# A change to a kernel

A Trainium2 kernel in raw Bass. Each change is traced through the code before it is run; then its result is given, and at the end why.

## The kernel

This version passes the check below. Parts that the changes do not touch are left out, as marked.

~~~python
from contextlib import ExitStack
import concourse.bass as bass
from concourse import mybir
import numpy as np
ALU = mybir.AluOpType
ACT = mybir.ActivationFunctionType
AX = mybir.AxisListType.X
F32 = mybir.dt.float32
I32 = mybir.dt.int32
P = 128
NODES = 6250
EDGES = 206250
CS, CV, H, AS, AV, NB = 64, 32, 4, 16, 8, 16
V3 = 3 * CV
C = CS + V3
BLOCKS = -(-NODES // P)
SUPER = -(-EDGES // 512) + (-(-EDGES // 512)) % 2
STEPS = SUPER + BLOCKS - 1
SCANG = -(-SUPER * 4 // P)
SCANT = SCANG * P
WY = 224
BIG = 1.5e38
FAR = 1 << 20
EPS = 1e-5
STEPS += STEPS % 2
# ... lines 26 to 33 stand in the diff
    ("l2s", 96, 64), ("l2v", 96, 32),
]
PLACE, PACKW = {}, 0
for _name, _rows, _cols in PACK:
# ... lines 38 to 62 stand in the diff
def gnn(nc, io):
    tab_src = nc.dram_tensor("tab_src", [BLOCKS * P, C], F32).ap()
# ... lines 65 to 67 left out
    with ExitStack() as top:
        pack = top.enter_context(nc.sbuf_tensor("pack_sb", [P, PACKW], F32))
# ... lines 70 to 73 left out
        yy = top.enter_context(nc.sbuf_tensor("yy", [P, 4 * SUPER], F32))
        psum = top.enter_context(nc.psum_tensor("psum", [P, 8, 512], F32))
        banks = [psum[:, i, :] for i in range(8)]
        g = dict(psum=psum, pack=pack, nodes=nodes, block128=block128, step_s=step_s, step_b=step_b, banks=banks, yy=yy,
                 tab_src=tab_src, tab_dst=tab_dst, tab_conv=tab_conv, h_dram=h_dram, io=io)
        def w(name):
            rows, at, cols = PLACE[name]
            return pack[0:rows, at:at + cols]
# ... lines 82 to 85 left out
            g["alpha"] = mid.enter_context(nc.sbuf_tensor("alpha", [P, SCANT, H], F32))
# ... lines 87 to 95 left out
def constants(nc, g):
    w, io, pack = g["w"], g["io"], g["pack"]
    scaled = [("m1_0", "k1_0", None), ("m1_1", "k1_1", None), ("m2_0", "k2_0", "r2_0"), ("m2_1", "k2_1", "r2_1"),
              ("m2_2", "k2_2", "r2_2")]
    plain = [("ts1", CS ** -0.5), ("tv1", CV ** -0.5),
             ("l2s", (CS + CV) ** -0.5 / 10.0), ("l2v", (CS + CV) ** -0.5 / 10.0)]
    with ExitStack() as ctx:
        sdst = ctx.enter_context(nc.sbuf_tensor("sdst", [P, 4], I32))
# ... lines 104 to 109 left out
        dotw = ctx.enter_context(nc.sbuf_tensor("dotw", [P, CS], F32))
        dots = ctx.enter_context(nc.sbuf_tensor("dots", [P, H], F32))
# ... lines 112 to 115 left out
        summed = ctx.enter_context(nc.semaphore("const_summed"))
        with nc.Block() as block:
# ... lines 118 to 124 left out
            def _(dve):
                links = [0]
                def link(ins):
                    links[0] += 1
                    ins.then_inc(chain, 1)
                    dve.wait_ge(chain, links[0])
# ... lines 131 to 135 left out
                    ins = dve.tensor_scalar(begun[:, c, :], w("count"), start2[:, c:c + 1], None, ALU.is_ge)
                link(ins)
                for name, const, factor in scaled:
                    if factor:
                        ins = dve.tensor_scalar(w(name), w(name), w(const), w(factor), ALU.mult, ALU.mult)
                    else:
# ... lines 142 to 157 stand in the diff
                link(dve.tensor_copy(s_f[:, :], g["banks"][0][:, 0:STEPS]))
                link(dve.tensor_tensor(b_f[:, :], w("count"), s_f[:, :], ALU.subtract))
# ... lines 160 to 169 left out
def node_tables(nc, g, tag, values, ts, tv, scales, outputs, base):
    w, banks = g["w"], g["banks"]
    with ExitStack() as ctx:
        def sb(name, shape):
            return ctx.enter_context(nc.sbuf_tensor(f"{tag}_{name}", shape, F32))
        def sem(name):
            return ctx.enter_context(nc.semaphore(f"{tag}_{name}"))
        width = outputs[0].shape[1]
        turn = width - CS
# ... lines 179 to 181 left out
        picked, turned, kept, mapped, summed, added = (sem(x) for x in ("picked", "turned", "kept", "mapped", "summed", "added"))
# ... lines 183 to 242 left out
                def body(t):
                    sp.wait_ge(summed, t.n + 1)
                    for o, table in enumerate(outputs):
                        sp.dma_start(table.rearrange("(b p) c -> b p c", p=P)[bass.ds(t.n, 1), :, :].rearrange("a p c -> (a p) c"),
                                     out[t.slot][:, o, :]).then_inc(stored[t.slot], 16)
# ... lines 248 to 266 left out
                def link(ins):
                    links[0] += 1
                    ins.then_inc(chain, 1)
                    dve.wait_ge(chain, links[0])
# ... lines 271 to 298 left out
def attention_edges(nc, g):
    w, psum, banks, io = g["w"], g["psum"], g["banks"], g["io"]
    with ExitStack() as ctx:
        def sb(name, shape, dt=F32):
# ... lines 303 to 342 stand in the diff
        minus = banks[7][:, 0:384].rearrange("p (k x c) -> p k x c", k=4, x=3)
# ... lines 344 to 350 stand in the diff
            return min(x, count * SUPER) if isinstance(x, int) else x
        with nc.Block() as block:
            @block.sync
            def _(sp):
                def body(m):
                    t = m + 4
                    if t.inside(SUPER):
# ... lines 358 to 395 stand in the diff
                dve.memset(g["alpha"][:, 4 * SUPER:SCANT, :], 0.0).then_inc(filled, 1)
                dve.wait_ge(filled, 1)
# ... lines 398 to 400 left out
                def body(m):
                    t = m
                    if t.inside(SUPER):
                        v = comps(msg[:, :, CS:C])
                        dve.wait_ge(summed, t.n + 1)
                        dve.wait_ge(ya_done, t.n + 1)
# ... lines 407 to 413 stand in the diff
                    if t.inside(SUPER):
# ... lines 415 to 421 stand in the diff
                    if t.inside(SUPER):
                        dve.wait_ge(outer_done, t.n + 1)
                        wait(dve, first_done, t.n)
                        dve.tensor_tensor(cross[:, :, 2::-2, :], plus[:, :, 0:2, :], minus[:, :, 1:3, :], ALU.subtract)
# ... lines 426 to 434 stand in the diff
                            .then_inc(spread, 1)
# ... lines 436 to 442 stand in the diff
                        dve.tensor_tensor(out[:, :, 0:384 - P].rearrange("p k (a c) -> p k a c", c=CS)[:, :, 0:4:3, :],
                                          b_w[:, :, 0:P].rearrange("p k (a c) -> p k a c", a=2),
# ... lines 445 to 453 left out
                    if t.inside(SUPER):
                        here = gated[t.slot4]
                        dve.wait_ge(gate_done, t.n + 1)
                        dve.wait_ge(yb_done, t.n + 1)
                        wait(dve, rest_done, t.n)
                        dve.wait_ge(cross_done, last(t.n + 3, 1))
# ... lines 460 to 477 stand in the diff
                        wait(dve, first_done, t.n)
                        wait(dve, outer_done, t.n)
                        dve.tensor_tensor(msg[:, :, :], gsrc[t.slot4][:, :, :], gdst[t.slot4][:, :, :], ALU.add).then_inc(summed, 1)
                    t = m + -2
                    if t.inside(SUPER):
# ... lines 483 to 493 stand in the diff
                        dve.wait_ge(yc_done, t.n + 1)
                        wait(dve, values_done, t.n)
                        dve.tensor_tensor(comps(path2[:, :, :]),
                                          values[t.slot][:, :, V3:P].unsqueeze(2).to_broadcast(three),
                                          yc.unsqueeze(3).to_broadcast(three), ALU.mult).then_inc(path2_done, 1)
# ... lines 499 to 506 stand in the diff
                        dve.tensor_tensor(hout[t.slot4][:, :, CS:C], path2[:, :, :], values[t.slot][:, :, 0:V3], ALU.add)\
                            .then_inc(values_done, 1)
# ... lines 509 to 521 stand in the diff
                    lo, rows = P * b, V3 if b == 2 else P
                    for k in range(4):
                        ins = pe.transpose(b_t[b % 2][0:rows, P * k:P * k + P], first[t.slot][:, k, lo:lo + rows], w("ident"))
                    ins.then_inc(pe_turned, 1)
                def turn2(t, b):
                    for k in range(4):
                        if b < 2:
                            what = second[t.slot][:, k, P * b:P * b + P]
                        else:
                            what = gated[t.slot4][:, k, 8:12, :].rearrange("p b c -> p (b c)")
                        ins = pe.transpose(b_t[(b + 1) % 2][:, P * k:P * k + P], what, w("ident"))
                    ins.then_inc(pe_turned2, 1)
                def maps(t, half):
# ... lines 535 to 543 stand in the diff
                    for i in range(2):
                        e = slice(P * (2 * half + i), P * (2 * half + i) + P)
# ... lines 546 to 549 left out
                def body(m):
# ... lines 551 to 565 stand in the diff
                    if t.inside(SUPER):
                        values_of(t, 1)
                    t = m + -1
                    if t.inside(SUPER):
                        pe.wait_ge(kept, 3 * t.n + 3)
# ... lines 571 to 577 stand in the diff
                    t = m + 1
                    if t.inside(SUPER):
# ... lines 580 to 606 stand in the diff
                    act.activation(first_t[b][0:rows, :], b_t[b % 2][0:rows, :], ACT.Copy).then_inc(kept, 1)
                def keep2(t, b):
                    act.wait_ge(pe_turned2, 3 * t.n + b + 1)
                    act.activation(second_t[b][:, :], b_t[(b + 1) % 2][:, :], ACT.Copy).then_inc(kept2, 1)
                def keep_values(t, half):
                    ks = slice(2 * half, 2 * half + 2)
                    act.wait_ge(pe_values, 2 * t.n + half + 1)
                    act.activation(values[t.slot][:, ks, :], b_h[:, :, 0:P], ACT.Copy)
                    act.activation(hout[t.slot4][:, ks, 0:CS], b_h[:, :, P:192], ACT.Copy).then_inc(values_kept, 1)
                def body(m):
# ... lines 617 to 624 stand in the diff
                        wait(act, stored[t.slot4], 16 * t.quarter)
# ... lines 626 to 631 stand in the diff
                        keep_values(t, 1)
# ... lines 633 to 665 stand in the diff
        def sb(name, shape, dt=F32):
            return ctx.enter_context(nc.sbuf_tensor(f"sm_{name}", shape, dt))
        def sem(name):
            return ctx.enter_context(nc.semaphore(f"sm_{name}"))
        logit = sb("logit", [P, H, SCANT])
# ... lines 671 to 678 left out
        first = sb("first", [P, 2, H])
        loaded, turned, kept, chain, ended, swapped, carried, returned, shifted, exped, back, back_kept = (
            sem(x) for x in ("loaded", "turned", "kept", "chain", "ended", "swapped", "carried", "returned",
                             "shifted", "exped", "back", "back_kept"))
# ... lines 683 to 724 left out
                def link(ins):
                    links[0] += 1
                    ins.then_inc(chain, 1)
                    dve.wait_ge(chain, links[0])
# ... lines 729 to 757 left out
    for sem, value in free:
        wait(sp, sem, value)
    for out, src, sem in loads:
        sp.dma_start(out, src[bass.ds(s, 1)].rearrange("a p c -> (a p) c")).then_inc(sem, 16)
def attention_aggregate(nc, g):
    w, banks, io, agg = g["w"], g["banks"], g["io"], g["agg"]
    W = C + H
    with ExitStack() as ctx:
        def sb(name, shape, dt=F32):
            return ctx.enter_context(nc.sbuf_tensor(f"ag_{name}", shape, dt))
        def sem(name):
            return ctx.enter_context(nc.semaphore(f"ag_{name}"))
        idx = [sb(f"idx{u}", [P, 8], I32) for u in range(8)]
        val = [sb(f"val{u}", [P, 4, C]) for u in range(8)]
# ... lines 772 to 775 left out
        nodes_in, zeroed, hot_done, weighted, ex_done, summed, added = (sem(x) for x in (
            "nodes_in", "zeroed", "hot_done", "weighted", "ex_done", "summed", "added"))
# ... lines 778 to 782 left out
                def body(t):
                    step_loads(sp, t, g["step_s"], ((weighted, t.n - 7), (hot_done, t.n - 7)),
                               ((idx[t.slot8][:, :], io["eidx"], loaded[t.slot8]),
                                (val[t.slot8][:, :, :].rearrange("p k c -> p (k c)"), g["h_dram"], loaded[t.slot8])))
# ... lines 787 to 806 left out
                def body(t):
                    s = act.value_load(g["step_s"][0:1, bass.ds(t.n, 1)], min_val=0, max_val=SUPER - 1)
                    ex = g["alpha"][:, bass.ds(4 * s, 4), :]
                    wait(act, weighted, t.n - 3)
                    wait(act, summed, t.n - 3)
                    act.activation(wide[t.slot4][:, :, :].rearrange("p k (x h) -> p k x h", h=H),
                                   ex.unsqueeze(2).to_broadcast([P, 4, 3, H]), ACT.Copy)
                    act.activation(exval[t.slot4][:, :, C:W], ex, ACT.Copy).then_inc(ex_done, 1)
# ... lines 815 to 839 left out
                def body(t):
                    pe.wait_ge(hot_done, t.n + 1)
                    pe.wait_ge(weighted, t.n + 1)
                    pe.wait_ge(ex_done, t.n + 1)
                    wait(pe, added, t.n - 3)
                    for k in range(4):
                        ins = pe.matmul(banks[t.slot4][:, 0:W], hot[t.slot4][:, k, :], exval[t.slot4][:, k, :],
                                        start=(k == 0), stop=(k == 3))
                    ins.then_inc(summed, 1)
                loop(pe, body, 0, STEPS, STEPS)
def node_update(nc, g, tag, columns, pick, chunks, base, factor):
    w, banks = g["w"], g["banks"]
# ... lines 852 to 854 left out
        picked, turned, kept, mapped, added = (ctx.enter_context(nc.semaphore(f"{tag}_{x}")) for x in (
            "picked", "turned", "kept", "mapped", "added"))
# ... lines 857 to 861 left out
                def body(m):
                    t = m + 1
                    if t.inside(BLOCKS):
                        wait(dve, turned, t.n - 1)
                        pick(dve, row[t.slot], t.n).then_inc(picked, 1)
                    t = m
                    if t.inside(BLOCKS):
                        there = base[:, bass.ds(t.n, 1), :].rearrange("p a c -> p (a c)")
                        dve.wait_ge(mapped, t.n + 1)
                        dve.scalar_tensor_tensor(there, there, factor, b_o[t.slot][:, 0:C], ALU.mult, ALU.add).then_inc(added, 1)
# ... lines 872 to 893 left out
                def body(t):
                    act.wait_ge(turned, t.n + 1)
                    wait(act, mapped, t.n - 1)
                    act.activation(feat[t.slot][0:tall, :, :].rearrange("p i q -> p (i q)"), b_t[t.slot][0:tall, 0:P * len(chunks)],
                                   ACT.Copy).then_inc(kept, 1)
# ... lines 899 to 925 left out
    w, psum, banks, io, agg = g["w"], g["psum"], g["banks"], g["io"], g["agg"]
    WW = 224
    with ExitStack() as ctx:
        def sb(name, shape, dt=F32):
            return ctx.enter_context(nc.sbuf_tensor(f"ce_{name}", shape, dt))
        def sem(name):
            return ctx.enter_context(nc.semaphore(f"ce_{name}"))
        idx_ring = sb("idx", [P, 8, 8], I32)
        idx = [idx_ring[:, u] for u in range(8)]
# ... lines 935 to 943 left out
        diag, plus = sb("diag", [P, 4, 3, CV]), sb("plus", [P, 4, 3, CV])
        cross, dot = sb("cross", [P, 4, 3, CV]), sb("dot", [P, 4, CV])
        loaded, gathered = ([sem(f"{x}{u}") for u in range(8)] for x in ("loaded", "gathered"))
        may_gather, zeroed, raw_done, outer_done, cross_done, plain_done, turned_y, dot_done, prod_done = (sem(x) for x in (
            "may_gather", "zeroed", "raw_done", "outer_done", "cross_done", "plain_done", "turned_y", "dot_done", "prod_done"))
        scaled, weights, summed, added = (sem(x) for x in ("scaled", "weights", "summed", "added"))
        b_w = [psum[:, 2 * u:2 * u + 2, :].rearrange("p b (k c) -> p (b k) c", k=2)[:, :, 0:WW] for u in range(2)]
        b_a = [banks[4 + u][:, 0:384] for u in range(2)]
        minus = banks[6][:, 0:384].rearrange("p (k x c) -> p k x c", k=4, x=3)
        yp = [banks[6][:, 384 + 24 * u:408 + 24 * u].rearrange("p (k j) -> p k j", k=4) for u in range(2)]
        iota = banks[7][:, 0:P]
        def comps(x):
            return x.rearrange("p k (x c) -> p k x c", c=CV)
# ... lines 957 to 959 left out
                def body(t):
                    step_loads(sp, t, g["step_s"], ((scaled, t.n - 7), (weights, t.n - 7), (plain_done, t.n - 7)),
                               ((idx[t.slot8][:, :], io["eidx"], loaded[t.slot8]),
                                (y[t.slot8][:, :, :].rearrange("p k j -> p (k j)"), io["ey6"], loaded[t.slot8]),
                                (query[t.slot8][:, :], io["query"], loaded[t.slot8])))
# ... lines 965 to 967 left out
                def body(t):
                    pool.wait_ge(loaded[t.slot8], 48 * (t.eighth + 1))
                    wait(pool, outer_done, t.n - 7)
                    pool.sem_inc(may_gather, 1)
                    for k in range(4):
                        pool.indirect_dma_start(node[t.slot8][:, k, :], None, g["tab_conv"],
                                                bass.IndirectOffsetOnAxis(ap=idx[t.slot8][:, k:k + 1], axis=0))\
                            .then_inc(gathered[t.slot8], 16)
# ... lines 976 to 1074 left out
def conv_output(nc, g):
# ... lines 1076 to 1081 left out
    with nc.semaphore("out_stored") as stored:
# ... lines 1083 to 1089 left out
def lay_pack(i):
    W = {name: np.zeros((rows, cols), np.float32) for name, rows, cols in PACK}
    L0 = {k[7:]: np.asarray(v) for k, v in i.items() if k.startswith("L0_gnn_")}
# ... lines 1093 to 1097 left out
    W["sidx"][:] = np.arange(4 * P).reshape(4, P).T
    W["ts0"][:, :CS], W["ts0"][:, CS:] = L0["Ws_src"], L0["Ws_dst"]
# ... lines 1100 to 1116 stand in the diff
    W["m2_2"][0:32, 64:96], W["m2_2"][64:96, 64:96] = Wvv[0:32], Wvv[32:64]
    W["m2_2"][32:64, 0:32], W["m2_2"][96:128, 32:64] = Wvv[96:128], Wvv[96:128]
# ... lines 1119 to 1125 left out
    for x in range(3):
        r, place = slice(CV * x, CV * x + CV), CV * ((x + 2) % 3)
# ... lines 1128 to 1138 left out
    for name, (rows, at, cols) in PLACE.items():
        out[0:rows, at:at + cols] = W[name].reshape(rows, cols)
    return out
def lay_inputs(i):
# ... lines 1143 to 1149 left out
    eidx = both.transpose(0, 3, 1, 2).reshape(SUPER, P, 8)
    far = np.array([FAR], dst.dtype)
    sdst = np.concatenate([far, dst[512::512], np.repeat(far, 512 - SUPER)]).reshape(4, P).T
    no = np.array([-1], dst.dtype)
# ... lines 1154 to 1161 stand in the diff
    right = np.concatenate([y0, np.ones_like(rbf)], 2).reshape(SUPER, 64, 256)
# ... lines 1163 to 1169 stand in the diff
    import numpy as _np
# ... lines 1171 to 1174 left out
    arrays, io = {}, {}
    for name, a in lay_inputs(inputs).items():
        a = _np.ascontiguousarray(a)
        arrays[f"in_{name}"] = a
        io[name] = nc.dram_tensor(f"in_{name}", a.shape, _mybir.dt.from_np(a.dtype), kind="ExternalInput").ap()
    io["out"] = nc.dram_tensor("out_nodes", (P, BLOCKS, C), F32, kind="ExternalOutput").ap()
# ... lines 1181 to 1185 left out
~~~

## The check

Each version is built for the chip and then run in the instruction-level simulator with its race detector on. The run must end, and the outputs must be finite and agree with the reference within bounds. A version can fail by a data race, a semaphore race, a deadlock, NaN or inf, wrong values, a read of memory that it has not written, or a refusal by the build. The simulator fills memory that was never written with NaN and refuses most reads of bytes that still belong to an earlier tile. The race detector takes semaphore waits and drains, with what follows from them, as order. Queue order serves between TensorE's matmuls and transposes, except in the row-tile case below; on another engine it does not order a compute instruction's write after an earlier compute instruction's read, whatever the distance. It also counts as data races, when nothing orders them, two engines on one PSUM bank and 32-partition quadrant, reads included; two matmuls from different row tiles of one tiling mode into one bank and quadrant; and two Pool instructions in which different Q7 cores both read or both write the same 16 partitions, the cores being counted from each operand's start partition. A wait on an engine's compute instruction covers its earlier compute instructions. Most reads of SBUF or PSUM bytes last written under another tensor's name are refused, padding included.

## Change 1, to the kernel above

~~~diff
--- before.py
+++ after.py
@@ -26,8 +26,8 @@
 PACK = [
     ("ident", 128, 128), ("ones", 128, 128), ("iota", 128, 128), ("count", 128, STEPS), ("sidx", 128, 4),
     ("ts0", 64, 128), ("tv0", 96, 192), ("gamma_s", 64, 1), ("beta_s", 64, 1), ("gamma_v", 96, 1),
-    ("wy", 128, WY), ("m1_0", 128, 196), ("m1_1", 128, 96), ("m1_2", 96, 96), ("val_t", 64, 128),
-    ("wg", 64, 32), ("adot", 128, 64), ("m2_0", 128, 96), ("m2_1", 128, 96), ("m2_2", 128, 96),
+    ("wy", 64, WY), ("m1_0", 128, 200), ("m1_1", 128, 96), ("m1_2", 96, 96), ("val_t", 64, 128),
+    ("wg", 64, 32), ("adot", 128, 72), ("m2_0", 128, 96), ("m2_1", 128, 96), ("m2_2", 128, 96),
     ("r2_0", 128, 1), ("r2_1", 128, 1), ("r2_2", 128, 1), ("k1_0", 128, 1), ("k1_1", 128, 1),
     ("k2_0", 128, 1), ("k2_1", 128, 1), ("k2_2", 128, 1), ("wps", 64, 64), ("wpv", 96, 96),
     ("ts1", 64, 128), ("tv1", 96, 192), ("tp", 128, 224),
@@ -38,25 +38,25 @@
     PLACE[_name] = (_rows, PACKW, _cols)
     PACKW += _cols
 class At:
-    def __init__(self, n, eighth, slot8):
-        self.n, self.eighth, self.slot8 = n, eighth, slot8
-        self.quarter, self.slot4 = 2 * eighth + slot8 // 4, slot8 % 4
-        self.half, self.slot = 4 * eighth + slot8 // 2, slot8 % 2
-        self.pair, self.odd = slot8 // 2, slot8 % 2
+    def __init__(self, n, turn, place, size):
+        self.n, self.turn, self.place, self.size = n, turn, place, size
+        self.quarter, self.slot4 = turn * (size // 4) + place // 4, place % 4
+        self.half, self.slot = turn * (size // 2) + place // 2, place % 2
+        self.eighth, self.slot8 = turn, place
     def __add__(self, d):
-        return At(self.n + d, self.eighth + (self.slot8 + d) // 8, (self.slot8 + d) % 8)
+        return At(self.n + d, self.turn + (self.place + d) // self.size, (self.place + d) % self.size, self.size)
     def inside(self, count):
         return not isinstance(self.n, int) or 0 <= self.n < count
-def loop(eng, body, first, last, count):
+def loop(eng, body, first, last, count, size=8):
     lo = 8
-    hi = (count - 8) // 8 * 8
+    hi = (count - 8) // size * size
     for m in range(first, lo):
-        body(At(m, m // 8, m % 8))
-    with eng.Fori(lo // 8, hi // 8) as i:
-        for u in range(8):
-            body(At(8 * i + u, i, u))
+        body(At(m, m // size, m % size, size))
+    with eng.Fori(lo // size, hi // size) as i:
+        for u in range(size):
+            body(At(size * i + u, i, u, size))
     for m in range(hi, last):
-        body(At(m, m // 8, m % 8))
+        body(At(m, m // size, m % size, size))
 def wait(eng, sem, value):
     if not isinstance(value, int) or value > 0:
         eng.wait_ge(sem, value)
@@ -142,16 +142,20 @@
                         ins = dve.tensor_scalar(w(name), w(name), w(const), None, ALU.mult)
                 for name, const in plain:
                     ins = dve.tensor_scalar(w(name), w(name), const, None, ALU.mult)
-                link(dve.tensor_scalar(w("adot"), w("adot"), 0.8, None, ALU.mult))
+                dots_of = w("adot").rearrange("p (h a) -> p h a", a=18)[:, :, 0:AS]
+                link(dve.tensor_scalar(dots_of, dots_of, 0.8, None, ALU.mult))
                 at = PLACE["tp"][1]
                 for a, b, const in ((128, 160, 2 ** -0.5), (160, 192, 0.5), (192, 224, 3 ** -0.5)):
                     ins = dve.tensor_scalar(pack[:, at + a:at + b], pack[:, at + a:at + b], const, None, ALU.mult)
                 link(ins)
                 dve.wait_ge(summed, 1)
-                dve.tensor_scalar(w("m1_0")[:, 128:160], g["banks"][1][:, 0:32], w("k1_0"), None, ALU.mult)
-                link(dve.tensor_tensor(dotw[:, :], w("m1_0")[:, 0:CS], w("adot"), ALU.mult))
+                dve.tensor_scalar(w("m1_0")[:, 136:168], g["banks"][1][:, 0:32], w("k1_0"), None, ALU.mult)
+                heads = w("m1_0")[:, 0:72].rearrange("p (h a) -> p h a", a=18)
+                link(dve.tensor_tensor(dotw[:, :].rearrange("p (h a) -> p h a", a=AS), heads[:, :, 0:AS], dots_of, ALU.mult))
                 link(dve.tensor_reduce(dots[:, :], dotw[:, :].rearrange("p (h a) -> p h a", a=AS), AX, ALU.add))
-                link(dve.tensor_scalar(w("m1_0")[:, 160:164], dots[:, :], 0.25, None, ALU.mult))
+                for at, const in ((AS, 0.25), (AS + 1, -0.25)):
+                    ins = dve.tensor_scalar(heads[:, :, at], dots[:, :], const, None, ALU.mult)
+                link(ins)
                 yy4 = yraw[:, :, :]
                 link(dve.tensor_tensor(ysq[:, :, :], yy4[:, :, 1:4], yy4[:, :, 1:4], ALU.mult))
                 link(dve.tensor_reduce(g["yy"][:, :], ysq[:, :, :], AX, ALU.add))
@@ -303,40 +307,41 @@
             return ctx.enter_context(nc.sbuf_tensor(f"ae_{name}", shape, dt))
         def sem(name):
             return ctx.enter_context(nc.semaphore(f"ae_{name}"))
-        idx = [sb(f"idx{u}", [P, 2, 8], I32) for u in range(4)]
-        y_pair = [sb(f"y{u}", [P, 2, 4, 6]) for u in range(4)]
-        y = [y_pair[u // 2][:, u % 2, :, :] for u in range(8)]
+        idx = [sb(f"idx{u}", [P, 8], I32) for u in range(4)]
+        y_early = [sb(f"y_early{u}", [P, 4, 6]) for u in range(4)]
+        y_late = [sb(f"y_late{u}", [P, 4, 6]) for u in range(4)]
+        yy = [sb(f"yy{u}", [P, 4]) for u in range(2)]
         gsrc = [sb(f"gsrc{u}", [P, 4, C]) for u in range(4)]
         gdst = [sb(f"gdst{u}", [P, 4, C]) for u in range(4)]
-        rin_both = [sb(f"rin{u}", [P, 512]) for u in range(2)]
-        rin = [rin_both[u // 2][64 * (u % 2):64 * (u % 2) + 64, :] for u in range(4)]
-        rbfy_both = sb("rbfy", [P, 256])
-        rbfy = [rbfy_both[64 * u:64 * u + 64, :] for u in range(2)]
+        rin = [sb(f"rin{u}", [64, 512]) for u in range(4)]
+        rbfy = [sb(f"rbfy{u}", [64, 256]) for u in range(2)]
         msg = sb("msg", [P, 4, C])
-        diag, plus = sb("diag", [P, 4, 4, CV]), sb("plus", [P, 4, 3, CV])
+        diag, plus = sb("diag", [P, 4, 3, CV]), sb("plus", [P, 4, 3, CV])
         cross, dot = sb("cross", [P, 4, 3, CV]), sb("dot", [P, 4, CV])
         first = [sb(f"first{u}", [P, 4, 352]) for u in range(2)]
-        mapped = [sb(f"mapped{u}", [P, 4, 196]) for u in range(2)]
+        mapped = [sb(f"mapped{u}", [P, 4, 200]) for u in range(2)]
         spare = g["nodes"][:, :, :].rearrange("p b c -> p (b c)")
         gated = [spare[:, 1664 * u:1664 * u + 1664].rearrange("p (k b c) -> p k b c", k=4, c=CV) for u in range(4)]
         second = [sb(f"second{u}", [P, 4, 256]) for u in range(2)]
-        scored, logit = sb("scored", [P, 4, CS]), sb("logit", [P, 16])
+        scored, bent = sb("scored", [P, 4, 72]), sb("bent", [P, 4, CV])
+        logit = [sb(f"logit{u}", [P, 16]) for u in range(2)]
         path2 = sb("path2", [P, 4, V3])
         values = [sb(f"values{u}", [P, 4, P]) for u in range(2)]
         hout = [sb(f"hout{u}", [P, 4, C]) for u in range(4)]
         first_t = [sb(f"first_t{b}", [P, 512]) for b in range(3)]
         second_t = [sb(f"second_t{b}", [P, 512]) for b in range(3)]
-        idx_in, y_in, rin_in, gathered = ([sem(f"{x}{u}") for u in range(4)] for x in ("idx_in", "y_in", "rin_in", "gathered"))
+        idx_in, early_in, late_in, rin_in, gathered = ([sem(f"{x}{u}") for u in range(4)] for x in (
+            "idx_in", "early_in", "late_in", "rin_in", "gathered"))
         stored = [sem(f"stored{u}") for u in range(4)]
         filled, may_gather = sem("filled"), sem("may_gather")
         ya_done, yb_done, yc_done, summed, spread, outer_done, cross_done, dot_done, first_done = (sem(x) for x in (
             "ya_done", "yb_done", "yc_done", "summed", "spread", "outer_done", "cross_done", "dot_done", "first_done"))
-        gate_done, outer2_done, rest_done, scored_done, logit_done, alpha_done, path2_done, values_done = (sem(x) for x in (
-            "gate_done", "outer2_done", "rest_done", "scored_done", "logit_done", "alpha_done", "path2_done", "values_done"))
+        gate_done, outer2_done, bent_done, rest_done, scored_done, logit_done, path2_done, values_done = (sem(x) for x in (
+            "gate_done", "outer2_done", "bent_done", "rest_done", "scored_done", "logit_done", "path2_done", "values_done"))
         pe_weights, pe_turned, pe_mapped, pe_turned2, pe_values = (sem(x) for x in (
             "pe_weights", "pe_turned", "pe_mapped", "pe_turned2", "pe_values"))
-        kept, mapped_kept, scaled, kept2, values_kept = (sem(x) for x in (
-            "kept", "mapped_kept", "scaled", "kept2", "values_kept"))
+        kept, mapped_kept, scaled, kept2, values_kept, yy_kept, logit_kept = (sem(x) for x in (
+            "kept", "mapped_kept", "scaled", "kept2", "values_kept", "yy_kept", "logit_kept"))
         b_w = psum[:, 0:2, :].rearrange("p b (k c) -> p (b k) c", c=256)[:, :, 0:WY]
         b_t, b_m = banks[2:4], psum[:, 4:6, :]
         b_h = banks[6].rearrange("p (k c) -> p k c", c=256)
@@ -344,7 +349,7 @@
         ya = banks[7][:, 384:404].rearrange("p (k j) -> p k j", k=4)
         yb = banks[7][:, 404:424].rearrange("p (k j) -> p k j", k=4)
         yc = banks[7][:, 424:436].rearrange("p (k j) -> p k j", k=4)
-        adot = banks[7][:, 436:436 + CS]
+        adot = banks[7][:, 436:508]
         def comps(x):
             return x.rearrange("p k (x c) -> p k x c", c=CV)
         def last(x, count):
@@ -358,38 +363,42 @@
                         wait(sp, spread, t.n - 3)
                         sp.dma_start(rin[t.slot4][:, :], io["rin"][t.n]).then_inc(rin_in[t.slot4], 16)
                     t = m + 6
-                    if t.inside(SUPER) and t.odd == 0:
-                        wait(sp, summed, t.n - 6)
-                        sp.dma_start(idx[t.pair][:, :, :], io["eidx2"][t.half].rearrange("p (a c) -> p a c", a=2))\
-                            .then_inc(idx_in[t.pair], 16)
+                    if t.inside(SUPER):
+                        wait(sp, gathered[t.slot4], 128 * t.quarter)
+                        sp.dma_start(idx[t.slot4][:, :], io["eidx"][t.n]).then_inc(idx_in[t.slot4], 16)
                     t = m + 2
-                    if t.inside(SUPER) and t.odd == 0:
-                        wait(sp, yc_done, t.n - 6)
-                        wait(sp, scaled, t.n - 6)
-                        sp.dma_start(y_pair[t.pair][:, :, :, :].rearrange("p a k j -> p (a k j)"), io["ey2"][t.half])\
-                            .then_inc(y_in[t.pair], 16)
+                    if t.inside(SUPER):
+                        wait(sp, yb_done, t.n - 3)
+                        sp.dma_start(y_early[t.slot4][:, :, :].rearrange("p k j -> p (k j)"), io["ey6"][t.n])\
+                            .then_inc(early_in[t.slot4], 16)
+                    t = m + -1
+                    if t.inside(SUPER):
+                        wait(sp, yc_done, t.n - 3)
+                        wait(sp, scaled, t.n - 3)
+                        sp.dma_start(y_late[t.slot4][:, :, :].rearrange("p k j -> p (k j)"), io["ey6"][t.n])\
+                            .then_inc(late_in[t.slot4], 16)
                     t = m + -5
                     if t.inside(SUPER):
                         sp.wait_ge(values_done, t.n + 1)
                         sp.dma_start(g["h_dram"][t.n].rearrange("p (k c) -> p k c", k=4), hout[t.slot4][:, :, :])\
                             .then_inc(stored[t.slot4], 16)
-                loop(sp, body, -6, SUPER + 5, SUPER)
+                loop(sp, body, -6, SUPER + 5, SUPER, 4)
                 for u in range(4):
                     sp.wait_ge(stored[u], 16 * (SUPER // 4))
             @block.gpsimd
             def _(pool):
                 def body(t):
-                    pool.wait_ge(idx_in[t.pair], 16 * (t.eighth + 1))
+                    pool.wait_ge(idx_in[t.slot4], 16 * (t.quarter + 1))
                     wait(pool, summed, t.n - 3)
                     pool.sem_inc(may_gather, 1)
                     for k in range(4):
                         pool.indirect_dma_start(gsrc[t.slot4][:, k, :], None, g["tab_src"],
-                                                bass.IndirectOffsetOnAxis(ap=idx[t.pair][:, t.odd, k:k + 1], axis=0))\
+                                                bass.IndirectOffsetOnAxis(ap=idx[t.slot4][:, k:k + 1], axis=0))\
                             .then_inc(gathered[t.slot4], 16)
                         pool.indirect_dma_start(gdst[t.slot4][:, k, :], None, g["tab_dst"],
-                                                bass.IndirectOffsetOnAxis(ap=idx[t.pair][:, t.odd, 4 + k:5 + k], axis=0))\
+                                                bass.IndirectOffsetOnAxis(ap=idx[t.slot4][:, 4 + k:5 + k], axis=0))\
                             .then_inc(gathered[t.slot4], 16)
-                loop(pool, body, 0, SUPER, SUPER)
+                loop(pool, body, 0, SUPER, SUPER, 4)
             @block.vector
             def _(dve):
                 dve.tensor_copy(adot, w("adot"))
@@ -407,7 +416,7 @@
                         wait(dve, cross_done, t.n)
                         wait(dve, dot_done, t.n)
                         wait(dve, rest_done, t.n - 2)
-                        for d, out in enumerate((diag[:, :, 0:3, :], plus[:, :, :, :], minus)):
+                        for d, out in enumerate((diag[:, :, :, :], plus[:, :, :, :], minus)):
                             ins = dve.tensor_tensor(out, v, cyclic(ya, d), ALU.mult)
                         ins.then_inc(outer_done, 1)
                     t = m + -2
@@ -415,7 +424,7 @@
                         dve.wait_ge(mapped_kept, 2 * t.n + 2)
                         wait(dve, scaled, t.n - 3)
                         wait(dve, outer2_done, t.n - 3)
-                        dve.tensor_tensor(gated[t.slot4][:, :, 0:8:2, :], comps(mapped[t.slot][:, :, 68:196]),
+                        dve.tensor_tensor(gated[t.slot4][:, :, 0:8:2, :], comps(mapped[t.slot][:, :, 72:200]),
                                           gated[t.slot4][:, :, 12:13, :].to_broadcast([P, 4, 4, CV]), ALU.mult)\
                             .then_inc(gate_done, 1)
                     t = m
@@ -426,9 +435,9 @@
                         dve.tensor_tensor(cross[:, :, 1, :], plus[:, :, 2, :], minus[:, :, 0, :], ALU.subtract).then_inc(cross_done, 1)
                     t = m + 1
                     if t.inside(SUPER):
-                        dve.wait_ge(y_in[t.pair], 16 * (t.eighth + 1))
+                        dve.wait_ge(early_in[t.slot4], 16 * (t.quarter + 1))
                         wait(dve, outer_done, t.n)
-                        dve.tensor_copy(ya, y[t.slot8][:, :, 1:6]).then_inc(ya_done, 1)
+                        dve.tensor_copy(ya, y_early[t.slot4][:, :, 1:6]).then_inc(ya_done, 1)
                         dve.wait_ge(rin_in[t.slot4], 16 * (t.quarter + 1))
                         wait(dve, pe_weights, t.n - 1)
                         dve.tensor_tensor(rbfy[t.slot][:, :], rin[t.slot4][:, 0:256], rin[t.slot4][:, 256:512], ALU.mult)\
@@ -436,7 +445,8 @@
                     t = m
                     if t.inside(SUPER):
                         out = first[t.slot]
-                        dve.tensor_reduce(dot[:, :, :], diag[:, :, 0:3, :].rearrange("p k x c -> p k c x"), AX, ALU.add)\
+                        wait(dve, bent_done, t.n - 2)
+                        dve.tensor_reduce(dot[:, :, :], diag[:, :, :, :].rearrange("p k x c -> p k c x"), AX, ALU.add)\
                             .then_inc(dot_done, 1)
                         dve.wait_ge(pe_weights, t.n + 1)
                         wait(dve, pe_turned, 3 * t.n - 3)
@@ -460,18 +470,20 @@
                         dve.wait_ge(dot_done, last(t.n + 3, 1))
                         for d, out in enumerate((diag[:, :, 0:3, :], plus[:, :, :, :], minus)):
                             dve.tensor_tensor(out, here[:, :, 0:6:2, :], cyclic(yb, d), ALU.mult)
-                        dve.tensor_tensor(diag[:, :, 3, :], here[:, :, 6, :],
-                                          g["yy"][:, bass.ds(4 * t.n, 4)].unsqueeze(2).to_broadcast([P, 4, CV]), ALU.mult)\
-                            .then_inc(outer2_done, 1)
+                        dve.wait_ge(yy_kept, t.n + 1)
+                        wait(dve, bent_done, t.n)
+                        dve.tensor_tensor(bent[:, :, :], here[:, :, 6, :], yy[t.slot][:, :].unsqueeze(2).to_broadcast([P, 4, CV]),
+                                          ALU.mult).then_inc(outer2_done, 1)
                     t = m + -1
                     if t.inside(SUPER):
-                        dve.wait_ge(y_in[t.pair], 16 * (t.eighth + 1))
+                        dve.wait_ge(early_in[t.slot4], 16 * (t.quarter + 1))
                         wait(dve, outer2_done, t.n)
-                        dve.tensor_copy(yb, y[t.slot8][:, :, 1:6]).then_inc(yb_done, 1)
+                        dve.tensor_copy(yb, y_early[t.slot4][:, :, 1:6]).then_inc(yb_done, 1)
                     t = m + -4
                     if t.inside(SUPER):
+                        dve.wait_ge(late_in[t.slot4], 16 * (t.quarter + 1))
                         wait(dve, path2_done, t.n)
-                        dve.tensor_copy(yc, y[t.slot8][:, :, 2:5]).then_inc(yc_done, 1)
+                        dve.tensor_copy(yc, y_late[t.slot4][:, :, 2:5]).then_inc(yc_done, 1)
                     t = m + 1
                     if t.inside(SUPER):
                         dve.wait_ge(gathered[t.slot4], 128 * (t.quarter + 1))
@@ -483,11 +495,11 @@
                         rest = second[t.slot]
                         dve.wait_ge(outer2_done, t.n + 1)
                         wait(dve, pe_turned2, 3 * t.n - 3)
+                        dve.wait_ge(first_done, last(t.n + 3, 1))
                         dve.tensor_tensor(gated[t.slot4][:, :, 9:12:2, :], plus[:, :, 0:2, :], minus[:, :, 1:3, :],
                                           ALU.subtract)
                         dve.tensor_tensor(rest[:, :, 0:CV], plus[:, :, 2, :], minus[:, :, 0, :], ALU.subtract)
-                        dve.tensor_reduce(rest[:, :, 224:256], diag[:, :, :, :].rearrange("p k x c -> p k c x"), AX, ALU.add)\
-                            .then_inc(rest_done, 1)
+                        dve.tensor_reduce(dot[:, :, :], diag[:, :, :, :].rearrange("p k x c -> p k c x"), AX, ALU.add).then_inc(rest_done, 1)
                     t = m + -4
                     if t.inside(SUPER):
                         dve.wait_ge(values_kept, 2 * t.n + 2)
@@ -499,8 +511,10 @@
                     t = m + -2
                     if t.inside(SUPER):
                         wait(dve, logit_done, t.n)
-                        dve.tensor_tensor(scored[:, :, :], mapped[t.slot][:, :, 0:CS], adot.unsqueeze(1).to_broadcast([P, 4, CS]),
+                        dve.tensor_tensor(scored[:, :, :], mapped[t.slot][:, :, 0:72], adot.unsqueeze(1).to_broadcast([P, 4, 72]),
                                           ALU.mult).then_inc(scored_done, 1)
+                        dve.wait_ge(rest_done, t.n + 1)
+                        dve.tensor_tensor(second[t.slot][:, :, 224:256], dot[:, :, :], bent[:, :, :], ALU.add).then_inc(bent_done, 1)
                     t = m + -4
                     if t.inside(SUPER):
                         dve.wait_ge(path2_done, t.n + 1)
@@ -509,13 +523,10 @@
                     t = m + -2
                     if t.inside(SUPER):
                         dve.wait_ge(scored_done, t.n + 1)
-                        wait(dve, alpha_done, t.n)
-                        dve.tensor_reduce(logit[:, :], scored[:, :, :].rearrange("p k (h a) -> p (k h) a", a=AS), AX, ALU.add)\
+                        wait(dve, logit_kept, t.n - 1)
+                        dve.tensor_reduce(logit[t.slot][:, :], scored[:, :, :].rearrange("p k (h a) -> p (k h) a", a=18), AX, ALU.add)\
                             .then_inc(logit_done, 1)
-                        dve.wait_ge(logit_done, t.n + 1)
-                        dve.tensor_tensor(g["alpha"][:, bass.ds(4 * t.n, 4), :], mapped[t.slot][:, :, CS:68],
-                                          logit[:, :].rearrange("p (k h) -> p k h", h=H), ALU.add).then_inc(alpha_done, 1)
-                loop(dve, body, -1, SUPER + 4, SUPER)
+                loop(dve, body, -1, SUPER + 4, SUPER, 4)
             @block.tensor
             def _(pe):
                 def turn(t, b):
@@ -535,9 +546,9 @@
                     wait(pe, mapped_kept, 2 * t.n + half)
                     for i in range(2):
                         e = slice(P * (2 * half + i), P * (2 * half + i) + P)
-                        pe.matmul(b_m[:, i, 0:196], first_t[0][:, e], w("m1_0"), start=True, stop=False)
-                        pe.matmul(b_m[:, i, 196:292], first_t[1][:, e], w("m1_1"), start=False, stop=False)
-                        ins = pe.matmul(b_m[:, i, 164:260], first_t[2][0:V3, e], w("m1_2"), start=False, stop=True)
+                        pe.matmul(b_m[:, i, 0:200], first_t[0][:, e], w("m1_0"), start=True, stop=False)
+                        pe.matmul(b_m[:, i, 200:296], first_t[1][:, e], w("m1_1"), start=False, stop=False)
+                        ins = pe.matmul(b_m[:, i, 168:264], first_t[2][0:V3, e], w("m1_2"), start=False, stop=True)
                     ins.then_inc(pe_mapped, 1)
                 def values_of(t, half):
                     wait(pe, values_kept, 2 * t.n + half)
@@ -551,15 +562,16 @@
                     t = m + -1
                     if t.inside(SUPER):
                         pe.wait_ge(first_done, t.n + 1)
-                        for b in range(2):
-                            wait(pe, kept2, 3 * t.n - 7 + b)
-                            turn(t, b)
+                        wait(pe, kept2, 3 * t.n - 7)
+                        turn(t, 0)
                     t = m + -4
                     if t.inside(SUPER):
                         pe.wait_ge(kept2, 3 * t.n + 3)
                         values_of(t, 0)
                     t = m + -1
                     if t.inside(SUPER):
+                        wait(pe, kept2, 3 * t.n - 6)
+                        turn(t, 1)
                         pe.wait_ge(kept, 3 * t.n + 1)
                         turn(t, 2)
                     t = m + -4
@@ -571,7 +583,7 @@
                         maps(t, 0)
                     t = m + -3
                     if t.inside(SUPER):
-                        pe.wait_ge(rest_done, t.n + 1)
+                        pe.wait_ge(bent_done, t.n + 1)
                         pe.wait_ge(scaled, t.n + 1)
                         pe.wait_ge(kept, last(3 * t.n + 8, 3))
                         turn2(t, 0)
@@ -580,27 +592,29 @@
                         pe.wait_ge(spread, t.n + 1)
                         wait(pe, first_done, t.n)
                         for k in (0, 2, 1, 3):
-                            q, e = 64 * t.slot + 32 * (k // 2), P * (k % 2)
-                            ins = pe.matmul(b_w[:, k, :], rbfy_both[q:q + 32, e:e + P], w("wy")[q:q + 32, :], start=True, stop=True)
+                            q, e = 32 * (k // 2), P * (k % 2)
+                            ins = pe.matmul(b_w[:, k, :], rbfy[t.slot][q:q + 32, e:e + P], w("wy")[q:q + 32, :], start=True, stop=True)
                         ins.then_inc(pe_weights, 1)
+                    t = m + -3
+                    if t.inside(SUPER):
+                        pe.wait_ge(kept, last(3 * t.n + 9, 3))
+                        turn2(t, 1)
                     t = m + -1
                     if t.inside(SUPER):
                         maps(t, 1)
                     t = m + -3
                     if t.inside(SUPER):
-                        pe.wait_ge(kept, last(3 * t.n + 9, 3))
-                        turn2(t, 1)
                         pe.wait_ge(kept2, 3 * t.n + 1)
                         turn2(t, 2)
-                loop(pe, body, -1, SUPER + 4, SUPER)
+                loop(pe, body, -1, SUPER + 4, SUPER, 4)
             @block.scalar
             def _(act):
                 def keep_maps(t, half):
                     ks = slice(2 * half, 2 * half + 2)
                     act.wait_ge(pe_mapped, 2 * t.n + half + 1)
-                    act.activation(mapped[t.slot][:, ks, 0:CS], b_m[:, :, 0:CS], ACT.Relu)
-                    act.activation(gated[t.slot4][:, ks, 8:13:2, :], comps(b_m[:, :, CS:160]), ACT.Sigmoid)
-                    act.activation(mapped[t.slot][:, ks, CS:196], b_m[:, :, 160:292], ACT.Copy).then_inc(mapped_kept, 1)
+                    act.activation(mapped[t.slot][:, ks, 0:72], b_m[:, :, 0:72], ACT.Relu)
+                    act.activation(gated[t.slot4][:, ks, 8:13:2, :], comps(b_m[:, :, 72:168]), ACT.Sigmoid)
+                    act.activation(mapped[t.slot][:, ks, 72:200], b_m[:, :, 168:296], ACT.Copy).then_inc(mapped_kept, 1)
                 def keep1(t, b):
                     rows = V3 if b == 2 else P
                     act.wait_ge(pe_turned, 3 * t.n + b + 1)
@@ -617,8 +631,7 @@
                     t = m + -1
                     if t.inside(SUPER):
                         wait(act, pe_mapped, 2 * t.n)
-                        for b in range(2):
-                            keep1(t, b)
+                        keep1(t, 0)
                     t = m + -4
                     if t.inside(SUPER):
                         wait(act, values_done, t.n - 1)
@@ -626,6 +639,7 @@
                         keep_values(t, 0)
                     t = m + -1
                     if t.inside(SUPER):
+                        keep1(t, 1)
                         keep1(t, 2)
                     t = m + -4
                     if t.inside(SUPER):
@@ -633,33 +647,39 @@
                     t = m + -1
                     if t.inside(SUPER):
                         wait(act, gate_done, t.n - 1)
-                        wait(act, alpha_done, t.n - 1)
+                        wait(act, logit_done, t.n - 1)
                         wait(act, pe_turned2, 3 * t.n - 9)
                         keep_maps(t, 0)
                     t = m + -3
                     if t.inside(SUPER):
                         wait(act, pe_values, 2 * t.n)
                         keep2(t, 0)
+                        act.wait_ge(logit_done, t.n + 1)
+                        act.activation(g["alpha"][:, bass.ds(4 * t.n, 4), :].rearrange("p k h -> p (k h)"), logit[t.slot][:, :], ACT.Copy)\
+                            .then_inc(logit_kept, 1)
                     t = m + -1
                     if t.inside(SUPER):
-                        keep_maps(t, 1)
+                        wait(act, outer2_done, t.n - 1)
+                        act.activation(yy[t.slot][:, :], g["yy"][:, bass.ds(4 * t.n, 4)], ACT.Copy).then_inc(yy_kept, 1)
                     t = m + -3
                     if t.inside(SUPER):
                         keep2(t, 1)
                     t = m + -2
                     if t.inside(SUPER):
                         act.wait_ge(gate_done, t.n + 1)
-                        act.wait_ge(y_in[t.pair], 16 * (t.eighth + 1))
+                        act.wait_ge(late_in[t.slot4], 16 * (t.quarter + 1))
                         wait(act, pe_turned2, 3 * t.n - 3)
                         for k in range(4):
                             ins = act.activation(second[t.slot][:, k, 32:224].rearrange("p (b c) -> p b c", c=CV), gated[t.slot4][:, k, 0:12:2, :],
-                                                 ACT.Identity,
-                                                 scale=y[t.slot8][:, k, 0:1])
+                                                 ACT.Identity, scale=y_late[t.slot4][:, k, 0:1])
                         ins.then_inc(scaled, 1)
                     t = m + -3
                     if t.inside(SUPER):
                         keep2(t, 2)
-                loop(act, body, 0, SUPER + 4, SUPER)
+                    t = m + -1
+                    if t.inside(SUPER):
+                        keep_maps(t, 1)
+                loop(act, body, 0, SUPER + 4, SUPER, 4)
 def segment_softmax(nc, g):
     w, banks, io, alpha = g["w"], g["banks"], g["io"], g["alpha"]
     with ExitStack() as ctx:
@@ -1100,17 +1120,19 @@
     W["ts1"][:, :CS], W["ts1"][:, CS:] = L1["lin1_w0"], L1["si_w0"]
     rbf = L0["W_rbf"]
     ss, sv, vs, vv0, vv1 = rbf[:, :64], rbf[:, 64:128], rbf[:, 128:160], rbf[:, 160:192], rbf[:, 192:224]
-    for lo in (0, 32, 64, 96):
+    for lo in (0, 32):
         W["wy"][lo:lo + 16, 0:64], W["wy"][lo:lo + 16, 192:224] = ss, vs
         W["wy"][lo + 16:lo + 32, 64:128], W["wy"][lo + 16:lo + 32, 128:160], W["wy"][lo + 16:lo + 32, 160:192] = sv, vv0, vv1
     for name in ("gamma_s", "beta_s"):
         W[name][:, 0] = L0[name]
     val, vval = L0["Ws_val"], L0["Wv_val"]
-    W["m1_0"][0:96, 0:64], W["m1_0"][0:96, 64:128], W["m1_0"][96:128, 164:196] = L0["W_alpha"], val, vval[96:128]
+    W["m1_0"][0:96, 72:136], W["m1_0"][96:128, 168:200] = val, vval[96:128]
+    for h in range(H):
+        W["m1_0"][0:96, 18 * h:18 * h + AS] = L0["W_alpha"][:, AS * h:AS * h + AS]
+        W["adot"][:, 18 * h:18 * h + AS], W["adot"][:, 18 * h + AS], W["adot"][:, 18 * h + AS + 1] = L0["alpha_dot"][0, h], 1, -1
     W["m1_1"][0:32, 0:32], W["m1_1"][32:64, 32:64], W["m1_1"][64:128, 64:96] = vval[96:128], vval[96:128], vval[0:64]
     W["val_t"][:, 0:96] = val.T
     W["wg"][:] = L0["Wg"]
-    W["adot"][:] = L0["alpha_dot"].reshape(1, 64)
     Wsv, Wvv = L0["Ws_vlin"], L0["Wv_vlin"]
     W["m2_0"][0:32, 0:32] = Wvv[96:128]
     W["m2_1"][0:32, 0:32], W["m2_1"][32:96, 32:96], W["m2_1"][96:128, 32:96] = Wvv[64:96], Wsv[0:64], Wsv[64:96]
@@ -1154,8 +1176,6 @@
     dst3 = np.stack([dst_all, np.concatenate([no, dst_all[:-1]]), np.concatenate([dst_all[1:], no])]).reshape(3, P, SCANT)
     y = np.pad(np.asarray(i["edge_attr_4"]), ((0, E - EDGES), (0, 0))).reshape(SUPER, 512, 4)
     ey6 = y.reshape(SUPER, 4, P, 4)[..., [0, 1, 2, 3, 1, 2]].transpose(0, 2, 1, 3).reshape(SUPER, P, 24)
-    def pairs(a):
-        return a.reshape(SUPER // 2, 2, P, -1).transpose(0, 2, 1, 3).reshape(SUPER // 2, P, -1)
     rbf = np.pad(np.asarray(i["edge_attr_16"]), ((0, E - EDGES), (0, 0))).reshape(SUPER, 2, 256, 16).transpose(0, 1, 3, 2)
     y0 = np.broadcast_to(y[:, :, 0].reshape(SUPER, 2, 1, 256), rbf.shape)
     left = np.concatenate([rbf, rbf], 2).reshape(SUPER, 64, 256)
@@ -1163,7 +1183,7 @@
     query = np.pad(np.asarray(i["edge_attr_64"]), ((0, E - EDGES), (0, 0))).reshape(SUPER, 2, 256, 64)
     query = query.transpose(0, 1, 3, 2).reshape(SUPER, P, 256)
     return dict(
-        pack=lay_pack(i), x=x, eidx=eidx, eidx2=pairs(eidx), ey6=ey6, sdst=sdst, dst3=dst3, ey2=pairs(ey6),
+        pack=lay_pack(i), x=x, eidx=eidx, ey6=ey6, sdst=sdst, dst3=dst3,
         rin=np.concatenate([left, right], 2), yall=y.reshape(4 * SUPER, P, 4).transpose(1, 0, 2),
         query=query)
 def kernel(**inputs):
~~~

### Trace

1. Hunks in order.
 - `PACK`: `wy` 64 rows, `m1_0` 200 columns, `adot` 72.
 - `At`/`loop`: ring size becomes a parameter; `pair` and `odd` go.
 - `constants`: `adot` and `m1_0` use heads of 18 columns; gate weights move to 136:168, linear columns to 18h+16 and 18h+17.
 - Edge buffers: `idx`, `y_early`, `y_late`, `yy`, `rin`, `rbfy`, `diag`, `mapped`, `scored`, `bent`, two `logit`; semaphores `early_in`, `late_in`, `bent_done`, `yy_kept`, `logit_kept`; `alpha_done` goes; PSUM `adot` is bank 7, 436:508.
 - SP and Pool: one step per load.
 - DVE: `dot` used twice, `bent`, logits; alpha moves to ACT.
 - PE and ACT: `turn(t, 1)`, `turn2(t, 1)`, `keep1(t, 1)` and `keep_maps(t, 1)` are moved; weights use rows 0:64.
 - Host layout follows; `eidx2` and `ey2` go.

2. Loop. SUPER = 403 + 1 = 404. With size 4, `hi` = 396 and Fori runs 2 to 99: m = 8 to 395, then 396 onward. At m = 8, `m + -1` has place -1, so turn 1, slot 3: step 7, quarter 1. The deepest look-ahead is 395 + 6 = 401, inside. For size 8, quarter = 2·turn + place//4, as before. SP ends at m = 408, storing step 403; each `stored` reaches 16·101. The ranges are exact.

3. Are the new columns right? `m1_0`: 0:72 heads, 72:136 value, 136:168 gate, 168:200 vector. The second matmul covers 200:296 and the third 168:264, each 4 above its old start. The start on 0:200 clears the bank's bits, so 200:296 overwrites and the third adds to 168:200 and 200:264. `keep_maps` splits at 72 and 168, leaving 128 columns for `mapped` 72:200; the gate reads those as 4×32. Bytes written match bytes read.

4. Is the leaky part kept? Columns 16 and 17 hold +0.25 and -0.25 of `dots`; after Relu, factors 1 and -1 give relu(z) - relu(-z) = z, the former linear term. `dots_of` scales only the 16 real columns by 0.8, so the 1 and -1 survive. `link` separates the scaling, `dotw`, `dots` and the column writes. The PSUM `adot` ends at 508, below 512, and that bank is used by DVE alone in the printed code. `scored` reads one PSUM input.

5. SP and Pool. `idx` for t waits `gathered[t.slot4]` at 128·quarter, eight gathers of 16 for each earlier turn; for t = 4 that is 128, all gathers of step 0. Could step 4's gathers meet that wait? They need `idx_in` 32, which comes from this load. Could they disturb DVE's wait for step 0? Gather 4 waits `summed` 1. Closed on both sides.

6. `y_early` for t = 4 waits `yb_done` 1; `yb` 0 is its last reader and `ya` 0 lies before it on DVE. `y_late` for t = 4 waits `yc_done` 1 and `scaled` 1, the two readers. SP body m needs `yb(m-2)`, `yc(m-5)` and `values(m-5)` from DVE body m-1, while DVE body m needs early step m+1 from SP body m-1. No ring forms. Each load semaphore's waiters have passed before its next increment.

7. `dot` now serves two reductions. In body 10: `dot(10)` waits `bent_done` 8, so the add for step 7, which read `dot`, is done. `first(10)` reads it; `rest(8)` waits `first_done` 11 before overwriting. The add for 8 waits `rest_done` 9. The read inside `first` is in omitted lines, but the printed `cross` wait on `first_done` t is also what orders the preceding dot use. Tail: `last` caps at 404, which `first(403)` reaches.

8. `diag`, `bent`, `yy`. `outer2(t)` waits `dot_done` t+3 for the diag read, `bent_done` t for the earlier add, and `yy_kept` t+1. ACT refills `yy[t.slot]` after `outer2_done` t-1, meaning step t-2. `outer(m+1)` waits `rest_done` m-1, covering `rest(m-2)`. `rest` waits `outer2_done` t+1, which carries `bent` as well.

9. `second` 224:256 is now written by the add. Its buffer was freed by `pe_turned2` 3t-3 in `rest(t)`, earlier on DVE. PE waits `bent_done` t+1, covering `rest` too, plus `scaled`, before turning. No byte is read unwritten.

10. Logit and alpha. DVE waits `logit_kept` t-1, so ACT has copied t-2 from that slot. ACT waits `logit_done` t+1. Removed `alpha_done` protected `mapped`: `keep_maps(t, 0)` now waits `logit_done` t-1, and `logit(t-2)` follows `scored(t-2)`; `gate_done` t-1 covers the other reader. ACT reaches step 403 at m = 406 of 407. The memset tail 1616:1664 is disjoint.

11. Banks 2 and 3. `turn(t, 0)` in bank 2 waits `kept2` 3t-7, which is `keep2(t-3, 1)`; `turn(t, 1)` in bank 3 waits 3t-6, `keep2(t-3, 2)`; `turn(t, 2)` waits `kept` 3t+1. `turn2(t, 0)` waits 3t+8, `turn2(t, 1)` waits 3t+9, `turn2(t, 2)` waits `kept2` 3t+1. Tail m = 405 has no `turn`; `kept2` 3·401+3 before `values_of` clears both banks.

12. Moved `maps(t, 1)`. It waits `mapped_kept` 2t+1, from `keep_maps(t, 0)`, and the next `maps(t+1, 0)` waits 2t+2, at the end of ACT's body. Does ACT's late copy close a cycle? DVE body m gates step m-2, needing the end of ACT body m-1. That body needs PE's `weights(m)`, `turn2(m-4, ·)` and `maps(m-2, 1)`, plus DVE `gate(m-3)`, `logit(m-4)` and `spread(m)`: all from bodies m-1 or earlier. Progress holds. For `gated`, ACT's write after its own `scaled(t-4)` read is ordered by `pe_turned2` 3t-9, since PE's `turn2(t-4)` waited `scaled`.

13. Weights. k = 0 and 1 use row tile 0 and bank 0; k = 2 and 3 use row tile 32 and bank 1. The Trainium skill's PSUM page makes two row tiles writing one bank × quadrant a collision; here each bank keeps one row tile, also across steps. Operands share the start partition. `rbfy` reuse waits `pe_weights` t-1.

14. Space grows by about 5.3 KiB per partition: `rin` +4096, `rbfy` +1024, `bent` +512, `diag` -512, the rest small. Printed edge tensors come to about 93 KiB. With pack, nodes, alpha and the `yy` table, roughly 168 KiB follows; omitted allocations prevent an exact total, though even another node-sized array of 31 KiB stays below 208 KiB.

15. No fault was found. The riskiest access is the second write of `dot` by `rest`, closed by `dve.wait_ge(first_done, last(t.n + 3, 1))`, with `bent_done` closing the return path. Remaining doubt lies in omitted lines and total space. The forecast is that the version should pass.

Verdict before the run: it passes the check (chance of passing: 84 in 100).

### Result

The version passed the check. It also gave the right result on a Trainium2 chip.

## Why change 1 passed

A near version read memory that it had not written, or went out of bounds:

~~~text
RuntimeError: Attempt to read data for sbuf tensor ae_diag (id: 67) accessed memory that's potentially conflicting with
  - ln0_square (line 257, 
~~~

From that version to this one:

~~~diff
--- before.py
+++ after.py
@@ -317,5 +317,5 @@
         rbfy = [sb(f"rbfy{u}", [64, 256]) for u in range(2)]
         msg = sb("msg", [P, 4, C])
-        diag, plus = sb("diag", [P, 4, 4, CV]), sb("plus", [P, 4, 3, CV])
+        diag, plus = sb("diag", [P, 4, 3, CV]), sb("plus", [P, 4, 3, CV])
         cross, dot = sb("cross", [P, 4, 3, CV]), sb("dot", [P, 4, CV])
         first = [sb(f"first{u}", [P, 4, 352]) for u in range(2)]
@@ -417,5 +417,5 @@
                         wait(dve, dot_done, t.n)
                         wait(dve, rest_done, t.n - 2)
-                        for d, out in enumerate((diag[:, :, 0:3, :], plus[:, :, :, :], minus)):
+                        for d, out in enumerate((diag[:, :, :, :], plus[:, :, :, :], minus)):
                             ins = dve.tensor_tensor(out, v, cyclic(ya, d), ALU.mult)
                         ins.then_inc(outer_done, 1)
@@ -447,5 +447,5 @@
                         out = first[t.slot]
                         wait(dve, bent_done, t.n - 2)
-                        dve.tensor_reduce(dot[:, :, :], diag[:, :, 0:3, :].rearrange("p k x c -> p k c x"), AX, ALU.add)\
+                        dve.tensor_reduce(dot[:, :, :], diag[:, :, :, :].rearrange("p k x c -> p k c x"), AX, ALU.add)\
                             .then_inc(dot_done, 1)
                         dve.wait_ge(pe_weights, t.n + 1)
~~~

The easiest place to break is the second reduction over `diag`. The old code wrote the fourth block, `diag[:, :, 3, :]`, with the `g["yy"]` product. This change sends that product to `bent`, so only three blocks are ever written: by the three-way products of the first stage and by `diag[:, :, 0:3, :]` in the second.

`rest` still reduces `diag[:, :, :, :]`. `sb("diag", [P, 4, 3, CV])` keeps it right, because the full slice is now exactly the three written blocks. The missing term returns through `second[t.slot][:, :, 224:256]`, `dot` plus `bent`, after `rest_done`.

The near version kept `[P, 4, 4, CV]`. Its message refuses a read of `ae_diag` whose bytes conflict with `ln0_square`. The likely reader is the `rest` reduction, since the first-stage one took only `0:3`. Block 3 had no writer under that name, and the check's stated rule refuses such a read. The code alone shows that leftover bytes would have entered the sum; a chip run of that version is not run.

Reusing `dot` is kept safe by `dve.wait_ge(first_done, last(t.n + 3, 1))`, and in the other direction by `wait(dve, bent_done, t.n - 2)`.

The trace in hindsight. The forecast was right. Steps 7, 8 and 9 carry it: the `dot`, `bent` and `second` orders recount correctly.

The trace never set the three written blocks of `diag` against the extent that `rest` reads, which is the risk the near version met; step 15 named `dot` instead. Step 9's "No byte is read unwritten" concerns `second`.

Step 14 recounts to 5392 bytes of growth and 95136 bytes of edge tensors, as stated. Its "roughly 168 KiB" rested on left-out shapes, as did step 7's read inside `first` and part of step 4's bank claim. The pass settles the space doubt and shows no race found there.

To carry over. When a change moves one product out of a block of a shared buffer, list the blocks still written and compare them with every full-slice reduction of that buffer; the tensor's extent must shrink, or the slice must, or the block must get another writer that leaves the reduction right.
